# A change to a kernel

A Trainium2 kernel in raw Bass. Each change is traced through the code before it is run; then its result is given, and at the end why.

## The inputs

From the reference program:

~~~python
kernel_name = 'mk_gnn_preln_d2_gnn_r8_896af3'
_drawn_inputs = setup_inputs
def setup_inputs(seed: int=0):
    np.random.seed(seed)
    _w = jnp.asarray
    def _rec_inputs():
        import jax
        import jax.numpy as jnp
        _gk = jax.random.key(seed)
        x = -8.776e-05 + 1 * jax.random.normal(jax.random.fold_in(_gk, 1), (1250, 512), jnp.float32)
        _s = jax.random.randint(jax.random.fold_in(_gk, 2), (20000,), 0, 1250, jnp.int32)
        _d = jax.random.randint(jax.random.fold_in(_gk, 3), (20000,), 0, 1250, jnp.int32)
        _loop = jnp.arange(1250, dtype=jnp.int32)
        src = jnp.concatenate([_s, _d, _loop])
        dst = jnp.concatenate([_d, _s, _loop])
        _o = jnp.argsort(dst, stable=True)
        src = src[_o]
        dst = dst[_o]
        edge_weight = jax.random.uniform(jax.random.fold_in(_gk, 13), (41250,), jnp.float32, 0.0, 0.999998)
        return (x, src, dst, edge_weight)
    x, src, dst, edge_weight = _rec_inputs()
    def _L0_gnn_setup():
        import jax, jax.numpy as jnp
        import numpy as np
        N_NODES = 1250
        N_EDGES = 20000
        D_FEAT = 512
        OUT_CH = 512
        key = jax.random.key(seed)
        k1, k2, k3, k4 = jax.random.split(key, 4)
        x = jax.random.normal(k1, (N_NODES, D_FEAT), dtype=jnp.float32)
        edge_index = jax.random.randint(k2, (N_EDGES, 2), 0, N_NODES, dtype=jnp.int64)
        W = jax.random.normal(k3, (OUT_CH, 2 * D_FEAT), dtype=jnp.float32) / np.sqrt(2 * D_FEAT)
        b = jax.random.normal(k4, (OUT_CH,), dtype=jnp.float32) * 0.01
        return {'x': x, 'edge_index': edge_index, 'num_local_nodes': N_NODES, 'W': W, 'b': b}
    _L0_gnn_all = _L0_gnn_setup()
    _L0_gnn_in = {k: v for k, v in _L0_gnn_all.items() if k in ('W', 'b')}
    del _L0_gnn_all
    def _L1_gnn_setup():
        import jax, jax.numpy as jnp
        import numpy as np
        N_NODES = 12500
        N_EDGES = 50000
        IN_FT = 512
        OUT_FT = 512
        key = jax.random.key(seed)
        k_feat, k_ei, k_ew, k_w, k_a = jax.random.split(key, 5)
        feat = jax.random.normal(k_feat, (N_NODES, IN_FT), dtype=jnp.float32)
        edge_index = jax.random.randint(k_ei, (2, N_EDGES), 0, N_NODES, dtype=jnp.int64)
        edge_weight = jax.random.uniform(k_ew, (N_EDGES,), dtype=jnp.float32)
        bound = float(np.sqrt(6.0 / (IN_FT + OUT_FT)))
        W = jax.random.uniform(k_w, (OUT_FT, IN_FT), dtype=jnp.float32, minval=-bound, maxval=bound)
        alpha = jnp.array(0.25, dtype=jnp.float32)
        return {'feat': feat, 'edge_index': edge_index, 'edge_weight': edge_weight, 'num_nodes': N_NODES, 'W': W, 'alpha': alpha}
    _L1_gnn_all = _L1_gnn_setup()
    _L1_gnn_in = {k: v for k, v in _L1_gnn_all.items() if k in ('W', 'alpha')}
    del _L1_gnn_all
    return {'x': x, 'src': src, 'dst': dst, 'edge_weight': edge_weight, 'L0_gnn_W': _L0_gnn_in['W'], 'L0_gnn_b': _L0_gnn_in['b'], 'L1_gnn_W': _L1_gnn_in['W'], 'L1_gnn_alpha': _L1_gnn_in['alpha']}
def setup_inputs(seed=0):
    import zlib
    import numpy as np
    out = dict(_drawn_inputs(seed))
    spreads = {}
    factors = {'L0_gnn_b': 3.811}
    for name, (base, spread) in spreads.items():
        noise = np.random.default_rng([zlib.crc32(name.encode()), seed]).standard_normal(out[name].shape)
        drawn = base * np.exp(spread * noise) if base else spread * noise
        out[name] = jnp.asarray(drawn.astype(out[name].dtype))
    for name, factor in factors.items():
        out[name] = (out[name] * factor).astype(out[name].dtype)
    return out
~~~

## The kernel

This version passes the check below. Parts that the changes do not touch are left out, as marked.

~~~python
from contextlib import ExitStack
import concourse.bass as bass
from concourse import mybir
ALU = mybir.AluOpType
ACT = mybir.ActivationFunctionType
AX = mybir.AxisListType
# ... lines 7 to 12 stand in the diff
D = 512
E = 41250
BN = 125
NBLK = N // BN
NBKT = NBLK * NBLK
EROWS = 125
ECOLS = E // EROWS
TILE = 128
GRP = 4
# ... lines 22 to 31 stand in the diff
MAGIC = 12582912.0
EPS = 1e-5
IN_RANGE = "the offsets come from counts of started blocks and buckets, 1 to 10 or 100 by construction"
assert EROWS * ECOLS == E and NCOUNT * COUNT_COLS == ECOLS and NCHUNK * CCOL == ECOLS and NCHUNK % 2 == 0 and (NGRP - 4) % 4 == 0
def build(nc, x, src, dst, edge_weight, w0, b0, w1, alpha, out):
    table_dram = nc.dram_tensor("edge_table", [P * NT, FIELDS], F32).ap()
    with ExitStack() as top:
        def sb(name, shape, dt, scope=top, side="left"):
            return scope.enter_context(nc.sbuf_tensor(name, shape, dt, side=side))
        def sem(name):
            return top.enter_context(nc.semaphore(name))
# ... lines 43 to 49 stand in the diff
        ident_b = sb("ident_b", [P, P], BF16)
        alpha_t = sb("alpha_t", [P, 1], F32)
        eps_t = sb("eps_t", [P, 1], F32)
        neg_mean = sb("neg_mean", [P, NBLK], F32)
        rstd = sb("rstd", [P, NBLK], F32)
        shift = sb("shift", [P, NBLK], F32)
        scope_ab = ExitStack()
        a_hi = sb("a_hi", [BN, NBLK * D], F32R, scope_ab, "right")
        a_lo = sb("a_lo", [BN, NBLK * D], F32R, scope_ab, "right")
        b_hi = sb("b_hi", [BN, NBLK * D], F32R, scope_ab, "right")
        b_lo = sb("b_lo", [BN, NBLK * D], F32R, scope_ab, "right")
        with ExitStack() as scope:
            def sb1(name, shape, dt):
                return sb(name, shape, dt, scope)
            src_i = sb1("src_i", [EROWS, ECOLS], I32)
            dst_i = sb1("dst_i", [EROWS, ECOLS], I32)
            weight = sb1("weight", [EROWS, ECOLS], F32)
# ... lines 67 to 77 stand in the diff
            ones = sb1("ones", [P, P], F32)
            row_count = sb1("row_count", [EROWS, NBKT], F32)
            zt = sb1("zt", [EROWS, NBKT], F32)
            tiles_of = sb1("tiles_of", [EROWS, NBKT], F32)
            tiles_to = sb1("tiles_to", [EROWS, NBKT], F32)
# ... lines 83 to 101 stand in the diff
            count_ps = psum[0:EROWS, 0, 0:NBKT]
# ... lines 103 to 108 stand in the diff
            w_loaded = sem("w_loaded")
            small_in = sem("small_in")
            consts = sem("consts")
            dconst = sem("dconst")
            pool_own = sem("pool_own")
            cleared = sem("cleared")
            cleared_dram = sem("cleared_dram")
            vstep = sem("vstep")
            payload_done = sem("payload_done")
            hot_ready = sem("hot_ready")
            hot_used = sem("hot_used")
            counted = sem("counted")
            count_out = sem("count_out")
            totals = sem("totals")
            base_ready = sem("base_ready")
# ... lines 124 to 131 stand in the diff
            scattered = [sem("scattered0"), sem("scattered1")]
            table_in = sem("table_in")
            act_own = sem("act_own")
            std_ready = sem("std_ready")
            rstd_ready = sem("rstd_ready")
            tr_ready = sem("tr_ready")
            tr_out = sem("tr_out")
            h_ready = sem("h_ready")
            hT_ready = sem("hT_ready")
            ab_ps = sem("ab_ps")
            ab_hi_out = sem("ab_hi_out")
            ab_low = sem("ab_low")
            ab_out = sem("ab_out")
            with nc.Block() as block:
                @block.sync
                def _(sp):
                    sp.dma_start(src_i[:], src.rearrange("(p c) -> p c", p=EROWS)).then_inc(edges_in, 16)
                    sp.dma_start(dst_i[:], dst.rearrange("(p c) -> p c", p=EROWS)).then_inc(edges_in, 16)
                    sp.dma_start(weight[:], edge_weight.rearrange("(p c) -> p c", p=EROWS)).then_inc(weight_in, 16)
                    sp.dma_start(S[0:BN], x.rearrange("(b p) d -> p b d", p=BN)).then_inc(x_in, 16)
                    sp.dma_start(w_in[:], w0.rearrange("(o p) i -> p o i", p=P)).then_inc(w_loaded, 16)
                    sp.dma_start(bias_row[:], b0.rearrange("(a d) -> a d", a=1)).then_inc(small_in, 16)
# ... lines 154 to 163 stand in the diff
                @block.gpsimd
# ... lines 165 to 171 stand in the diff
                                       pattern=[[-1, P]], channel_multiplier=1).then_inc(consts, 1)
                    pool.affine_select(out=before[:], in_=ones[:], compare_op=ALU.is_gt, fill=0.0, base=0,
                                       pattern=[[1, P]], channel_multiplier=-1).then_inc(consts, 1)
                    pool.iota(bkt_small[:, 0:1], [[0, 1]], base=0, channel_multiplier=1,
                              allow_small_or_imprecise_dtypes=True).then_inc(consts, 1)
                    pool.wait_ge(cleared_dram, 16)
                    with pool.Fori(0, NCHUNK // 2) as it:
                        for k in range(2):
# ... lines 180 to 186 stand in the diff
                @block.vector
                def _(dve):
                    steps = [0]
                    def own(ins):
                        steps[0] += 1
                        ins.then_inc(vstep, 1)
                        dve.wait_ge(vstep, steps[0])
# ... lines 194 to 197 left out
                    own(dve.tensor_copy(node_f[:, 1, :], dst_i[:]))
                    own(dve.tensor_scalar(blk_a[:], node_f[:], -(BN - 1) / 2, 1.0 / BN, ALU.add, ALU.mult))
                    own(dve.tensor_scalar(blk_b[:], blk_a[:], MAGIC, None, ALU.add))
# ... lines 201 to 223 stand in the diff
                    own(dve.tensor_scalar(zt[:], total_ps, (TILE - 1) / 2, 1.0 / TILE, ALU.add, ALU.mult))
                    own(dve.tensor_scalar(tiles_to[:], zt[:], MAGIC, None, ALU.add))
                    own(dve.tensor_scalar(tiles_of[:], tiles_to[:], -MAGIC, None, ALU.add))
# ... lines 227 to 236 left out
                    own(dve.scalar_tensor_tensor(out=start, in0=grp_b, scalar=float(GRP), in1=first_of_blk,
                                                 op0=ALU.mult, op1=ALU.subtract))
                    own(dve.tensor_tensor(tile_base.rearrange("p (s d) -> p s d", s=NBLK),
# ... lines 240 to 293 stand in the diff
                    own(dve.tensor_copy(col_base, base_col_ps))
                    own(dve.tensor_scalar(started[:], iota[0:NBKT, :], col_base, None, ALU.is_ge))
                    own(dve.tensor_scalar(t1, n_bkt, -(NBLK - 1) / 2, 1.0 / NBLK, ALU.add, ALU.mult))
# ... lines 297 to 299 left out
                    own(dve.tensor_scalar(src_start, t1, 0.0, None, ALU.is_equal))
                    own(dve.tensor_scalar(dst_coef, src_start, -float(NBLK), 1.0, ALU.mult, ALU.add))
                    dve.memset(all_one, 1.0).then_inc(started_ready, 1)
# ... lines 303 to 315 stand in the diff
                        for k in range(COUNT_COLS):
                            mm = pe.matmul(count_ps, ident_b[0:EROWS, 0:EROWS], onehot[c % 2][:, k, :],
                                           start=(c == 0 and k == 0), stop=(c == NCOUNT - 1 and k == COUNT_COLS - 1))
                        mm.then_inc(counted if c == NCOUNT - 1 else hot_used, 1)
# ... lines 320 to 324 left out
                    for i in range(2 * KC):
                        if i >= 2:
                            pe.wait_ge(tr_out, i - 1)
                        for o in range(KC):
# ... lines 329 to 363 stand in the diff
                    act.copy(ident_b[:], ident[:]).then_inc(ab_out, 1)
                    act.mul(minus_ident[:], ident[:], -1.0).then_inc(act_own, 1)
                    act.copy(ident_r[:], ident[:]).then_inc(act_own, 1)
                    act.wait_ge(x_in, 16)
# ... lines 368 to 381 stand in the diff
                    act.wait_ge(dconst, 2)
                    act.activation(sums[:, 2, :], sums[:, 1, :], ACT.Sqrt, bias=eps_t[0:BN, :],
                                   scale=1.0 / D).then_inc(std_ready, 1)
                    for i in range(2 * KC):
# ... lines 386 to 410 stand in the diff
        hot_d = [sb(f"hot_d{k}", [P, GRP, OHW], BF16, scope) for k in range(2)]
        hot_w = sb("hot_w", [P, 2, GRP, OHW], F32R, scope)
# ... lines 413 to 418 left out
        turn_ps = psum_scope.enter_context(nc.psum_tensor("turn_ps", [BN, GRP * P], F32))
        node_ps = [psum_scope.enter_context(nc.psum_tensor(f"node_ps{k}", [BN, D], F32)) for k in range(2)]
        m_ps = psum_scope.enter_context(nc.psum_tensor("m_ps", [BN, GRP, P], F32))
        m_clear = sem("m_clear")
        hots_s = sem("hots_s")
        hots_d = sem("hots_d")
# ... lines 425 to 433 left out
        m_added = sem("m_added")
        with nc.Block() as block:
# ... lines 436 to 450 stand in the diff
                    group(it * 2 + 1, 1)
            @block.tensor
            def _(pe):
                def turn(hot, identity):
                    for j in range(GRP):
                        mm = pe.matmul(turn_ps[:, j * P:(j + 1) * P], hot[:, j, 0:BN], identity[:],
                                       start=True, stop=True)
                    mm.then_inc(turn_ready, 1)
# ... lines 459 to 463 left out
                def weights(g, k):
                    pe.wait_ge(hots_w, g * 2 + 2)
                    for j in range(GRP):
                        for f in range(2):
                            mm = pe.matmul(m_ps[:, j, 0:OHW], hot_s[k][:, j, 0:BN], hot_w[:, f, j, :],
                                           start=(f == 0), stop=(f == 1))
                    mm.then_inc(m_ready, 1)
                def offsets(g):
                    _, at = nc.values_load_multi_w_load_instructions(
# ... lines 473 to 476 left out
                def group(g, k, at, first=False, last=False):
                    a_rows = bass.ds(at[GRP], D)
                    for j in range(GRP):
# ... lines 480 to 483 left out
                        if j == 3 and not last:
                            pe.wait_ge(hots_s, g + 2)
# ... lines 486 to 490 left out
                        pe.matmul(edge_ps[j][:], ts, a_lo[:, a_rows], start=False, stop=True).then_inc(edge_ready, 1)
# ... lines 492 to 510 left out
                with pe.Fori(0, (NGRP - 4) // 4) as it:
                    at = [offsets(it * 4 + 2 + i) for i in range(4)]
# ... lines 513 to 520 left out
            def _(act):
                def group(g, k, first=False, last=False):
                    for j in range(GRP):
                        act.wait_ge(edge_ready, g * GRP + j + 1)
                        act.activation(msg_hi[j][:], edge_ps[j][:], ACT.Relu).then_inc(hi_ready, 1)
                        if j == 2 and not last:
                            act.wait_ge(turn_ready, g * 2 + 3)
                            act.copy(turned_d[1 - k][:], turn_ps[:]).then_inc(turned, 1)
                        if j == 3 and not last:
                            act.wait_ge(turn_ready, g * 2 + 4)
                            act.copy(turned_s[1 - k][:], turn_ps[:]).then_inc(turned, 1)
                act.wait_ge(turn_ready, 1)
                act.copy(turned_d[0][:], turn_ps[:]).then_inc(turned, 1)
                act.wait_ge(turn_ready, 2)
                act.copy(turned_s[0][:], turn_ps[:]).then_inc(turned, 1)
# ... lines 536 to 543 left out
            def _(dve):
                def offsets(g):
                    _, at = nc.values_load_multi_w_load_instructions(
# ... lines 547 to 550 left out
                def add_sums(g, k, at, first=False):
# ... lines 552 to 555 left out
                    rows = S.rearrange("p b d -> p (b d)")[0:BN, bass.ds(row, D)]
                    dve.tensor_tensor(rows, rows, node_ps[k][:], ALU.add).then_inc(node_added, 1)
                def add_weights(g, at, first=False):
# ... lines 559 to 572 stand in the diff
                        dve.scalar_tensor_tensor(out=msg_lo[j][:], in0=edge_ps[j][:], scalar=0.0,
                                                 in1=msg_hi[j][:].bitcast(F32), op0=ALU.max,
                                                 op1=ALU.subtract).then_inc(lo_ready, 1)
# ... lines 576 to 595 stand in the diff
                    at = [offsets(it * 4 + 1 + i) for i in range(4)]
                    for i in range(4):
# ... lines 598 to 600 left out
                at = offsets(NGRP - 1)
# ... lines 602 to 605 left out
        with ExitStack() as tail:
            def sb3(name, shape, dt):
                return sb(name, shape, dt, tail, "right")
            G = sb3("G", [BN, NBLK, D], F32)
# ... lines 610 to 618 left out
            psum = tail.enter_context(nc.psum_tensor("psum3", [P, 8, 512], F32))
# ... lines 620 to 633 left out
            with nc.Block() as block:
                @block.sync
                def _(sp):
                    sp.dma_start(w1_in[:], w1.rearrange("(o p) i -> p o i", p=P)).then_inc(w1_loaded, 16)
                    for b in range(NBLK):
                        sp.wait_ge(out_ready, b + 1)
                        sp.dma_start(out[b * BN:(b + 1) * BN, :], result[b % 2][:]).then_inc(stored[b % 2], 16)
                    for k in range(2):
                        sp.wait_ge(stored[k], 16 * (NBLK // 2))
# ... lines 643 to 670 left out
                def _(act):
# ... lines 672 to 677 left out
                    for b in range(NBLK):
                        if b >= 2:
                            act.wait_ge(tr3, KC + b - 1)
                        act.activation(h2[b % 2][:], S[0:BN, b, :], ACT.Relu, bias=shift[0:BN, b:b + 1],
                                       scale=rstd[0:BN, b:b + 1]).then_inc(h2_ready, 1)
# ... lines 683 to 742 left out
~~~

## The check

Each version is built for the chip and then run in the instruction-level simulator with its race detector on. The run must end, and the outputs must be finite and agree with the reference within bounds. A version can fail by a data race, a semaphore race, a deadlock, NaN or inf, wrong values, a read of memory that it has not written, or a refusal by the build. The simulator fills memory that was never written with NaN and refuses most reads of bytes that still belong to an earlier tile.

## Change 1, to the kernel above

~~~diff
--- before.py
+++ after.py
@@ -7,6 +7,7 @@
 F32 = mybir.dt.float32
 F32R = mybir.dt.float32r
 BF16 = mybir.dt.bfloat16
+F16 = mybir.dt.float16
 I32 = mybir.dt.int32
 P = 128
 N = 1250
@@ -22,10 +23,15 @@
 MAXT = (E + (TILE - 1) * NBKT) // TILE + NBLK * (GRP - 1)
 NGRP = MAXT // GRP
 NT = NGRP * GRP
-FIELDS = 4
+FIELDS = 2
 COUNT_COLS = 15
 NCOUNT = ECOLS // COUNT_COLS
-CCOL = 5
+CCOL = 15
+DMA_COLS = 10
+PE_COLS = CCOL - DMA_COLS
+PIECES = 5
+RING = 5
+NEXT = 3
 NCHUNK = ECOLS // CCOL
 KC = D // P
 OHW = BN + 1
@@ -43,7 +49,10 @@
         S = sb("S", [P, NBLK, D], F32)
         ident = sb("ident", [P, P], F32)
         iota = sb("iota", [P, NT], F32)
-        table = sb("table", [P, NT, FIELDS], F32)
+        local_s = sb("local_s", [P, NT], F32)
+        local_d = sb("local_d", [P, NT], F32)
+        weight_h = sb("weight_h", [P, NT], F32R)
+        weight_l = sb("weight_l", [P, NT], F32)
         expand_at = sb("expand_at", [1, NGRP, 2 * GRP], I32)
         gather_at = sb("gather_at", [1, NGRP, 2 * GRP], I32)
         ident_r = sb("ident_r", [P, P], F32R)
@@ -67,11 +76,15 @@
             node_f = sb1("node_f", [EROWS, 2, ECOLS], F32)
             blk_a = sb1("blk_a", [EROWS, 2, ECOLS], F32)
             blk_b = sb1("blk_b", [EROWS, 2, ECOLS], F32)
-            weight_hi = sb1("weight_hi", [EROWS, ECOLS], F32R)
             bucket = sb1("bucket", [EROWS, ECOLS], F32)
-            bucket_b = sb1("bucket_b", [EROWS, ECOLS], BF16)
-            iota_b = sb1("iota_b", [EROWS, NBKT], BF16)
             payload = sb1("payload", [EROWS, ECOLS, FIELDS], F32)
+            pieces = sb1("pieces", [EROWS, ECOLS, PIECES], BF16)
+            raw = sb1("raw", [P, NT, FIELDS], F32)
+            code, weight_all = raw[:, :, 0], raw[:, :, 1]
+            iota_h = sb1("iota_h", [EROWS, NT], F16)
+            hot_tile = [sb1(f"hot_tile{k}", [EROWS, NT], BF16) for k in range(RING)]
+            hot_lane = [sb1(f"hot_lane{k}", [EROWS, TILE], BF16) for k in range(RING)]
+            lane_piece = [sb1(f"lane_piece{k}", [EROWS, PIECES, TILE], BF16) for k in range(RING)]
             onehot = [sb1(f"onehot{k}", [EROWS, COUNT_COLS, NBKT], BF16) for k in range(2)]
             minus_ident = sb1("minus_ident", [P, P], F32R)
             before = sb1("before", [P, P], F32)
@@ -83,19 +96,22 @@
             tile_base = sb1("tile_base", [EROWS, NBKT], F32)
             blk_small = sb1("blk_small", [EROWS, 6, NBLK], F32)
             ones_row = sb1("ones_row", [EROWS, NBKT], F32)
-            slot_next = [sb1(f"slot_next{k}", [EROWS, NBKT], F32) for k in range(2)]
-            picked = sb1("picked", [EROWS, NBKT], F32)
+            slot_next = [sb1(f"slot_next{k}", [EROWS, NBKT], F32) for k in range(NEXT)]
+            picked = [sb1(f"picked{k}", [EROWS, NBKT], F32) for k in range(2)]
             slot = [sb1(f"slot{k}", [EROWS, CCOL], F32) for k in range(2)]
-            slot_tile = sb1("slot_tile", [EROWS, 3, CCOL], F32)
-            stage_row = [sb1(f"stage_row{k}", [EROWS, CCOL], I32) for k in range(2)]
-            stage_pay = [sb1(f"stage_pay{k}", [EROWS, CCOL, FIELDS], F32) for k in range(2)]
+            tile_no = [sb1(f"tile_no{k}", [EROWS, CCOL], F32) for k in range(2)]
+            lane = [sb1(f"lane{k}", [EROWS, CCOL], F32) for k in range(2)]
+            slot_tmp = sb1("slot_tmp", [EROWS, 2, CCOL], F32)
+            stage_row = [sb1(f"stage_row{k}", [EROWS, DMA_COLS], I32) for k in range(2)]
+            stage_pay = [sb1(f"stage_pay{k}", [EROWS, DMA_COLS, FIELDS], F32) for k in range(2)]
+            stage_piece = [sb1(f"stage_piece{k}", [EROWS, PE_COLS, PIECES], F32) for k in range(2)]
             started = sb1("started", [NBKT, NT], F32)
             bkt_small = sb1("bkt_small", [NBKT, 8], F32)
             w_in = sb1("w_in", [P, KC, 2 * D], F32)
             w0T = sb1("w0T", [P, 2 * KC, D], F32)
             bias_row = sb1("bias_row", [1, D], F32)
-            h1 = [sb1(f"h1_{k}", [BN, D], F32) for k in range(2)]
-            h1T = [sb1(f"h1T{k}", [P, KC, BN], F32) for k in range(2)]
+            h1 = sb1("h1", [BN, D], F32)
+            h1T = sb1("h1T", [P, KC, BN], F32)
             gate = sb1("gate", [P, 2], F32)
             sums = sb1("sums", [BN, 3, NBLK], F32)
             psum = scope.enter_context(nc.psum_tensor("psum1", [P, 8, 512], F32))
@@ -103,6 +119,8 @@
             total_ps = psum[0:EROWS, 0, 128:128 + NBKT]
             above_ps = psum[0:EROWS, 0, 256:256 + NBKT]
             base_col_ps = psum[0:NBKT, 0, 384:385]
+            code_ps = psum[:, 2, 0:NT]
+            weight_ps = psum[:, 3, 0:NT]
             edges_in = sem("edges_in")
             weight_in = sem("weight_in")
             x_in = sem("x_in")
@@ -124,8 +142,10 @@
             base_col = sem("base_col")
             started_ready = sem("started_ready")
             tables_ps = sem("tables_ps")
-            slots_moved = sem("slots_moved")
-            slot_found = sem("slot_found")
+            slot_step = sem("slot_step")
+            col_hot = sem("col_hot")
+            pieces_ready = sem("pieces_ready")
+            placed = sem("placed")
             slot_math = sem("slot_math")
             staged = sem("staged")
             chunk_taken = sem("chunk_taken")
@@ -154,10 +174,10 @@
                     sp.dma_start(alpha_t[:], alpha.rearrange("(a d) -> a d", a=1).to_broadcast([P, 1])).then_inc(small_in, 16)
                     sp.wait_ge(cleared, 1)
                     sp.dma_start(table_dram.rearrange("(p t) f -> p (t f)", p=P),
-                                 table.rearrange("p t f -> p (t f)")).then_inc(cleared_dram, 16)
+                                 raw.rearrange("p t f -> p (t f)")).then_inc(cleared_dram, 16)
                     for k in range(2):
-                        sp.wait_ge(scattered[k], 16 * CCOL * (NCHUNK // 2))
-                    sp.dma_start(table.rearrange("p t f -> p (t f)"),
+                        sp.wait_ge(scattered[k], 16 * DMA_COLS * (NCHUNK // 2))
+                    sp.dma_start(raw.rearrange("p t f -> p (t f)"),
                                  table_dram.rearrange("(p t) f -> p (t f)", p=P)).then_inc(table_in, 16)
                     sp.wait_ge(table_in, 16)
                     sp.wait_ge(small_in, 32)
@@ -165,7 +185,7 @@
                 def _(pool):
                     pool.iota(iota[:], [[1, NT]], base=0, channel_multiplier=0,
                               allow_small_or_imprecise_dtypes=True).then_inc(consts, 1)
-                    pool.memset(table[:], -1.0).then_inc(cleared, 1)
+                    pool.memset(raw[:], 0.0).then_inc(cleared, 1)
                     pool.memset(ones[:], 1.0).then_inc(pool_own, 1)
                     pool.wait_ge(pool_own, 1)
                     pool.affine_select(out=ident[:], in_=ones[:], compare_op=ALU.is_equal, fill=0.0, base=0,
@@ -180,7 +200,7 @@
                             pool.wait_ge(staged, it * 4 + 2 * (k + 1))
                             pool.tensor_tensor(gate[:, k:k + 1], ones[:, 0:1], ones[:, 1:2],
                                                ALU.add).then_inc(chunk_taken, 1)
-                            for c in range(CCOL):
+                            for c in range(DMA_COLS):
                                 pool.indirect_dma_start(
                                     table_dram[:, :], bass.IndirectOffsetOnAxis(ap=stage_row[k][:, c:c + 1], axis=0),
                                     stage_pay[k][:, c, :], None).then_inc(scattered[k], 16)
@@ -201,23 +221,29 @@
                     own(dve.tensor_scalar(blk_a[:], blk_b[:], -MAGIC, None, ALU.add))
                     own(dve.scalar_tensor_tensor(out=bucket[:], in0=blk_a[:, 0, :], scalar=float(NBLK),
                                                  in1=blk_a[:, 1, :], op0=ALU.mult, op1=ALU.add))
-                    own(dve.tensor_copy(bucket_b[:], bucket[:]))
                     dve.wait_ge(consts, 1)
-                    own(dve.tensor_copy(iota_b[:], iota[0:EROWS, 0:NBKT]))
                     for c in range(NCOUNT):
                         if c >= 2:
                             dve.wait_ge(hot_used, c - 1)
                         shape = [EROWS, COUNT_COLS, NBKT]
                         dve.tensor_tensor(onehot[c % 2][:],
-                                          bucket_b[:, c * COUNT_COLS:(c + 1) * COUNT_COLS].unsqueeze(2).to_broadcast(shape),
-                                          iota_b[:].unsqueeze(1).to_broadcast(shape), ALU.is_equal).then_inc(hot_ready, 1)
+                                          bucket[:, c * COUNT_COLS:(c + 1) * COUNT_COLS].unsqueeze(2).to_broadcast(shape),
+                                          iota[0:EROWS, 0:NBKT].unsqueeze(1).to_broadcast(shape), ALU.is_equal).then_inc(hot_ready, 1)
                     for k in range(2):
-                        own(dve.scalar_tensor_tensor(out=payload[:, :, k], in0=blk_a[:, k, :], scalar=-float(BN),
+                        own(dve.scalar_tensor_tensor(out=blk_b[:, k, :], in0=blk_a[:, k, :], scalar=-float(BN),
                                                      in1=node_f[:, k, :], op0=ALU.mult, op1=ALU.add))
+                    own(dve.tensor_scalar(pieces[:, :, 0], blk_b[:, 0, :], 1.0, None, ALU.add))
+                    own(dve.tensor_scalar(pieces[:, :, 1], blk_b[:, 1, :], 1.0, float(TILE), ALU.add, ALU.mult))
+                    own(dve.tensor_tensor(payload[:, :, 0], pieces[:, :, 0], pieces[:, :, 1], ALU.add))
                     dve.wait_ge(weight_in, 16)
-                    own(dve.tensor_copy(weight_hi[:], weight[:]))
-                    own(dve.tensor_copy(payload[:, :, 2], weight_hi[:].bitcast(F32)))
-                    own(dve.tensor_tensor(payload[:, :, 3], weight[:], weight_hi[:].bitcast(F32), ALU.subtract))
+                    own(dve.tensor_copy(payload[:, :, 1], weight[:]))
+                    left = weight[:]
+                    for k in range(2, PIECES):
+                        own(dve.tensor_copy(pieces[:, :, k], left))
+                        if k < PIECES - 1:
+                            own(dve.tensor_tensor(blk_b[:, k % 2, :], left, pieces[:, :, k], ALU.subtract))
+                            left = blk_b[:, k % 2, :]
+                    own(dve.tensor_copy(iota_h[:], iota[0:EROWS, :]))
                     dve.wait_ge(counted, 1)
                     dve.tensor_copy(row_count[:], count_ps).then_inc(count_out, 1)
                     dve.wait_ge(totals, 1)
@@ -240,54 +266,68 @@
                                           zt.rearrange("p (s d) -> p s d", s=NBLK),
                                           start.unsqueeze(2).to_broadcast([EROWS, NBLK, NBLK]), ALU.add))
                     dve.scalar_tensor_tensor(out=slot_next[0][:], in0=tile_base[:], scalar=float(TILE), in1=above_ps,
-                                             op0=ALU.mult, op1=ALU.add).then_inc(slots_moved, 1)
-                    dve.memset(picked[:], 0.0).then_inc(slot_found, 1)
+                                             op0=ALU.mult, op1=ALU.add).then_inc(slot_step, 1)
                     dve.wait_ge(std_ready, 1)
                     dve.reciprocal(rstd[0:BN, :], sums[:, 2, :]).then_inc(rstd_ready, 1)
                     dve.wait_ge(rstd_ready, 1)
                     dve.tensor_tensor(shift[0:BN, :], neg_mean[0:BN, :], rstd[0:BN, :], ALU.mult).then_inc(rstd_ready, 1)
-                    def slots_of_chunk(it, k, first):
+                    def hot_column(m, k, i, first):
+                        r = (k * PE_COLS + i) % RING
+                        if not first:
+                            dve.wait_ge(placed, m * PE_COLS + (i + 1 - RING))
+                        c = DMA_COLS + i
+                        dve.tensor_scalar(hot_tile[r][:], iota_h[:], tile_no[k][:, c:c + 1], None, ALU.is_equal)
+                        dve.tensor_scalar(hot_lane[r][:], iota_h[:, 0:TILE], lane[k][:, c:c + 1], None,
+                                          ALU.is_equal).then_inc(col_hot, 1)
+                    def slots_of_chunk(it, k, first=False, behind=True):
+                        m = it * 2 + k
                         for c in range(CCOL):
                             n = it * (2 * CCOL) + (k * CCOL + c)
-                            col = bucket[:, c + k * CCOL:c + k * CCOL + 1] if first else \
-                                bucket[:, bass.ds(it * (2 * CCOL) + (k * CCOL + c), 1)]
-                            now, then = slot_next[(k * CCOL + c) % 2], slot_next[(k * CCOL + c + 1) % 2]
-                            dve.wait_ge(slots_moved, n + 1)
-                            dve.wait_ge(slot_found, n + 1)
-                            if c == 0 and not (first and k == 0):
-                                dve.wait_ge(slot_math, (it * 2 + k) * 4)
-                            dve.scalar_tensor_tensor(out=picked[:], in0=iota[0:EROWS, 0:NBKT], scalar=col, in1=now[:],
-                                                     op0=ALU.is_equal, op1=ALU.mult,
-                                                     accum_out=slot[k][:, c:c + 1]).then_inc(slot_found, 1)
+                            col = bucket[:, c + k * CCOL:c + k * CCOL + 1] if first else bucket[:, bass.ds(n, 1)]
+                            now, then = slot_next[c % NEXT], slot_next[(c + 1) % NEXT]
+                            dve.wait_ge(slot_step, 1 if first and k + c == 0 else n * 2)
                             dve.scalar_tensor_tensor(out=then[:], in0=iota[0:EROWS, 0:NBKT], scalar=col, in1=now[:],
-                                                     op0=ALU.is_equal, op1=ALU.add).then_inc(slots_moved, 1)
-                        base = (it * 2 + k) * 4
-                        whole, tile_no, lane = (slot_tile[:, i, :] for i in range(3))
-                        dve.wait_ge(slot_found, it * (2 * CCOL) + (k + 1) * CCOL + 1)
+                                                     op0=ALU.is_equal, op1=ALU.add).then_inc(slot_step, 1)
+                            dve.scalar_tensor_tensor(out=picked[(k * CCOL + c) % 2][:], in0=iota[0:EROWS, 0:NBKT],
+                                                     scalar=col, in1=now[:], op0=ALU.is_equal, op1=ALU.mult,
+                                                     accum_out=slot[k][:, c:c + 1]).then_inc(slot_step, 1)
+                            if behind and c % 3 == 2:
+                                if c == 2:
+                                    dve.wait_ge(slot_math, m * 4)
+                                hot_column(m - 1, 1 - k, c // 3, first)
+                        whole, shifted = slot_tmp[:, 0, :], slot_tmp[:, 1, :]
+                        dve.wait_ge(slot_step, it * (4 * CCOL) + (2 * (k + 1) * CCOL + 1))
                         if not first:
-                            dve.wait_ge(chunk_taken, it * 2 + (k - 1))
-                            dve.wait_ge(scattered[k], it * (16 * CCOL))
+                            dve.wait_ge(chunk_taken, m - 1)
+                            dve.wait_ge(scattered[k], it * (16 * DMA_COLS))
+                            dve.wait_ge(pieces_ready, m * PE_COLS - PE_COLS)
                         if not (first and k == 0):
-                            dve.wait_ge(staged, (it * 2 + k) * 2)
+                            dve.wait_ge(staged, m * 2)
                         dve.tensor_scalar(whole, slot[k][:], -(TILE - 1) / 2, 1.0 / TILE, ALU.add, ALU.mult).then_inc(slot_math, 1)
-                        dve.wait_ge(slot_math, base + 1)
-                        dve.tensor_scalar(lane, whole, MAGIC, None, ALU.add).then_inc(slot_math, 1)
-                        dve.wait_ge(slot_math, base + 2)
-                        dve.tensor_scalar(tile_no, lane, -MAGIC, None, ALU.add).then_inc(slot_math, 1)
-                        dve.wait_ge(slot_math, base + 3)
-                        dve.scalar_tensor_tensor(out=lane, in0=tile_no, scalar=-float(TILE), in1=slot[k][:],
+                        dve.wait_ge(slot_math, m * 4 + 1)
+                        dve.tensor_scalar(shifted, whole, MAGIC, None, ALU.add).then_inc(slot_math, 1)
+                        dve.wait_ge(slot_math, m * 4 + 2)
+                        dve.tensor_scalar(tile_no[k][:], shifted, -MAGIC, None, ALU.add).then_inc(slot_math, 1)
+                        dve.wait_ge(slot_math, m * 4 + 3)
+                        dve.scalar_tensor_tensor(out=lane[k][:], in0=tile_no[k][:], scalar=-float(TILE), in1=slot[k][:],
                                                  op0=ALU.mult, op1=ALU.add).then_inc(slot_math, 1)
-                        dve.wait_ge(slot_math, base + 4)
-                        dve.scalar_tensor_tensor(out=stage_row[k][:], in0=lane, scalar=float(NT), in1=tile_no,
-                                                 op0=ALU.mult, op1=ALU.add).then_inc(staged, 1)
-                        pay = payload[:, k * CCOL:(k + 1) * CCOL, :] if first else \
-                            payload[:, bass.ds(it * (2 * CCOL) + k * CCOL, CCOL), :]
-                        dve.tensor_copy(stage_pay[k][:], pay).then_inc(staged, 1)
-                    slots_of_chunk(0, 0, True)
-                    slots_of_chunk(0, 1, True)
+                        cols = payload[:, k * CCOL:k * CCOL + DMA_COLS, :] if first else \
+                            payload[:, bass.ds(m * CCOL, DMA_COLS), :]
+                        dve.tensor_copy(stage_pay[k][:], cols).then_inc(staged, 1)
+                        dve.wait_ge(slot_math, m * 4 + 4)
+                        dve.scalar_tensor_tensor(out=stage_row[k][:], in0=lane[k][:, 0:DMA_COLS], scalar=float(NT),
+                                                 in1=tile_no[k][:, 0:DMA_COLS], op0=ALU.mult, op1=ALU.add).then_inc(staged, 1)
+                        cols = pieces[:, k * CCOL + DMA_COLS:(k + 1) * CCOL, :] if first else \
+                            pieces[:, bass.ds(m * CCOL + DMA_COLS, PE_COLS), :]
+                        dve.tensor_copy(stage_piece[k][:], cols)
+                    slots_of_chunk(0, 0, first=True, behind=False)
+                    slots_of_chunk(0, 1, first=True)
                     with dve.Fori(1, NCHUNK // 2) as it:
-                        slots_of_chunk(it, 0, False)
-                        slots_of_chunk(it, 1, False)
+                        slots_of_chunk(it, 0)
+                        slots_of_chunk(it, 1)
+                    dve.wait_ge(slot_math, NCHUNK * 4)
+                    for i in range(PE_COLS):
+                        hot_column(NCHUNK - 1, 1, i, False)
                     dve.wait_ge(consts, 4)
                     dve.wait_ge(base_col, 1)
                     n_bkt, t1, t2, t3, src_start, col_base, dst_coef, all_one = (bkt_small[:, i:i + 1] for i in range(8))
@@ -303,13 +343,23 @@
                     dve.wait_ge(tables_ps, 1)
                     own(dve.tensor_scalar(expand_at[:, :, 0:GRP], psum[0:1, 1, 0:NT].rearrange("p (g j) -> p g j", j=GRP),
                                           float(NBLK - 1), float(D), ALU.add, ALU.mult))
-                    own(dve.tensor_scalar(gather_at[:, :, 0:GRP], psum[0:1, 3, 0:NT].rearrange("p (g j) -> p g j", j=GRP),
+                    own(dve.tensor_scalar(gather_at[:, :, 0:GRP], psum[0:1, 7, 0:NT].rearrange("p (g j) -> p g j", j=GRP),
                                           -1.0, float(BN), ALU.add, ALU.mult))
                     for at in (expand_at, gather_at):
-                        own(dve.tensor_scalar(at[:, :, GRP], psum[0:1, 2, 0:NGRP], -1.0, float(D), ALU.add, ALU.mult))
+                        own(dve.tensor_scalar(at[:, :, GRP], psum[0:1, 6, 0:NGRP], -1.0, float(D), ALU.add, ALU.mult))
+                    dve.wait_ge(placed, NCHUNK * PE_COLS)
+                    dve.wait_ge(table_in, 16)
+                    own(dve.tensor_tensor(code, code, code_ps, ALU.add))
+                    own(dve.tensor_tensor(weight_all, weight_all, weight_ps, ALU.add))
+                    own(dve.tensor_scalar(local_s[:], code, -(TILE - 2) / 2, 1.0 / TILE, ALU.add, ALU.mult))
+                    own(dve.tensor_scalar(weight_l[:], local_s[:], MAGIC, None, ALU.add))
+                    own(dve.tensor_scalar(local_d[:], weight_l[:], -MAGIC, None, ALU.add))
+                    own(dve.scalar_tensor_tensor(out=local_s[:], in0=local_d[:], scalar=-float(TILE), in1=code,
+                                                 op0=ALU.mult, op1=ALU.add))
+                    own(dve.tensor_copy(weight_h[:], weight_all))
+                    own(dve.tensor_tensor(weight_l[:], weight_all, weight_h[:].bitcast(F32), ALU.subtract))
                 @block.tensor
                 def _(pe):
-                    pe.wait_ge(hot_ready, 1)
                     pe.wait_ge(ab_out, 1)
                     for c in range(NCOUNT):
                         pe.wait_ge(hot_ready, c + 1)
@@ -329,35 +379,49 @@
                             mm = pe.transpose(psum[:, 4 + i % 2, o * P:(o + 1) * P], w_in[:, o, i * P:(i + 1) * P], ident[:])
                         mm.then_inc(tr_ready, 1)
                     pe.wait_ge(small_in, 32)
-                    for b in range(NBLK):
+                    def place(it, cols, first=False):
+                        for i in cols:
+                            pe.wait_ge(pieces_ready, it * (2 * PE_COLS) + i + 1)
+                            for q in range(PIECES):
+                                mm = pe.matmul(code_ps if q < 2 else weight_ps, lane_piece[i % RING][:, q, :],
+                                               hot_tile[i % RING][:], start=(first and i == 0 and q in (0, 2)),
+                                               stop=True, skip_group_check=True)
+                            mm.then_inc(placed, 1)
+                    def product(b, m):
+                        pe.wait_ge(ab_out, b * 2 + 1 + m)
+                        ps = psum[0:BN, 6 + m, :]
+                        if m == 0:
+                            pe.matmul(ps, ones[0:1, 0:BN], bias_row[:], start=True, stop=False)
+                        for c in range(KC):
+                            mm = pe.matmul(ps, h1T[:, c, :], w0T[:, m * KC + c, :],
+                                           start=(m == 1 and c == 0), stop=(c == KC - 1))
+                        mm.then_inc(ab_ps, 1)
+                    place(0, range(2 * PE_COLS), first=True)
+                    with pe.Fori(1, NCHUNK // 2) as it:
+                        b = it - 1
+                        pe.wait_ge(tr_out, b + 2 * KC)
                         pe.wait_ge(h_ready, b + 1)
-                        pe.wait_ge(tr_out, 2 * KC + b - 1)
                         for c in range(KC):
-                            mm = pe.transpose(psum[:, 4 + b % 2, c * BN:(c + 1) * BN], h1[b % 2][:, c * P:(c + 1) * P],
-                                              ident[0:BN, 0:BN])
+                            mm = pe.transpose(psum[:, 4, c * BN:(c + 1) * BN], h1[:, c * P:(c + 1) * P], ident[0:BN, 0:BN])
                         mm.then_inc(tr_ready, 1)
-                        pe.wait_ge(tr_out, 2 * KC + b + 1)
+                        place(it, range(0, 2))
+                        pe.wait_ge(tr_out, b + 2 * KC + 1)
+                        product(b, 0)
+                        place(it, range(2, 4))
+                        product(b, 1)
+                        place(it, range(4, 6))
                         for m in range(2):
-                            if b >= 1:
-                                pe.wait_ge(ab_out, 2 * b + m)
-                            ps = psum[0:BN, 6 + m, :]
-                            if m == 0:
-                                pe.matmul(ps, ones[0:1, 0:BN], bias_row[:], start=True, stop=False)
-                            for c in range(KC):
-                                mm = pe.matmul(ps, h1T[b % 2][:, c, :], w0T[:, m * KC + c, :],
-                                               start=(m == 1 and c == 0), stop=(c == KC - 1))
-                            mm.then_inc(ab_ps, 1)
-                        for m in range(2):
-                            pe.wait_ge(ab_hi_out, 2 * b + m + 1)
+                            pe.wait_ge(ab_hi_out, b * 2 + m + 1)
                             pe.matmul(psum[0:BN, 6 + m, :], minus_ident[0:BN, 0:BN],
-                                      (a_hi, b_hi)[m][:, b * D:(b + 1) * D], start=False, stop=True,
+                                      (a_hi, b_hi)[m][:, bass.ds(b * D, D)], start=False, stop=True,
                                       skip_group_check=True).then_inc(ab_low, 1)
-                    pe.wait_ge(slots_moved, 1)
+                        place(it, range(6, 10))
                     pe.matmul(base_col_ps, tile_base[0:1, :], ones[0:1, 0:1], start=True, stop=True).then_inc(base_col, 1)
                     pe.wait_ge(started_ready, 1)
+                    pe.wait_ge(ab_out, 2 * NBLK + 1)
                     pe.matmul(psum[0:1, 1, 0:NT], bkt_small[:, 6:7], started[:], start=True, stop=True)
-                    pe.matmul(psum[0:1, 2, 0:NGRP], bkt_small[:, 4:5], started[:, 0:NT:GRP], start=True, stop=True)
-                    pe.matmul(psum[0:1, 3, 0:NT], bkt_small[:, 7:8], started[:], start=True, stop=True).then_inc(tables_ps, 1)
+                    pe.matmul(psum[0:1, 6, 0:NGRP], bkt_small[:, 4:5], started[:, 0:NT:GRP], start=True, stop=True)
+                    pe.matmul(psum[0:1, 7, 0:NT], bkt_small[:, 7:8], started[:], start=True, stop=True).then_inc(tables_ps, 1)
                 @block.scalar
                 def _(act):
                     act.wait_ge(consts, 3)
@@ -368,14 +432,14 @@
                     steps = 2
                     for b in range(NBLK):
                         act.wait_ge(act_own, steps)
-                        act.activation(h1[0][:], S[0:BN, b, :], ACT.Identity, accum_out=sums[:, 0, b:b + 1]).then_inc(act_own, 1)
+                        act.activation(h1[:], S[0:BN, b, :], ACT.Identity, accum_out=sums[:, 0, b:b + 1]).then_inc(act_own, 1)
                         steps += 1
                     act.wait_ge(act_own, steps)
                     act.mul(neg_mean[0:BN, :], sums[:, 0, :], -1.0 / D).then_inc(act_own, 1)
                     steps += 1
                     for b in range(NBLK):
                         act.wait_ge(act_own, steps)
-                        act.activation(h1[0][:], S[0:BN, b, :], ACT.Square, bias=neg_mean[0:BN, b:b + 1],
+                        act.activation(h1[:], S[0:BN, b, :], ACT.Square, bias=neg_mean[0:BN, b:b + 1],
                                        accum_out=sums[:, 1, b:b + 1]).then_inc(act_own, 1)
                         steps += 1
                     act.wait_ge(act_own, steps)
@@ -386,25 +450,36 @@
                         act.wait_ge(tr_ready, i + 1)
                         act.copy(w0T[:, i, :], psum[:, 4 + i % 2, :]).then_inc(tr_out, 1)
                     act.wait_ge(rstd_ready, 2)
-                    def normed(b):
-                        if b >= 2:
-                            act.wait_ge(tr_ready, 2 * KC + b - 1)
-                        act.activation(h1[b % 2][:], S[0:BN, b, :], ACT.Relu, bias=shift[0:BN, b:b + 1],
-                                       scale=rstd[0:BN, b:b + 1]).then_inc(h_ready, 1)
-                    normed(0)
-                    for b in range(NBLK):
-                        act.wait_ge(tr_ready, 2 * KC + b + 1)
-                        if b >= 2:
-                            act.wait_ge(ab_ps, 2 * b - 2)
-                        act.copy(h1T[b % 2][:], psum[:, 4 + b % 2, 0:KC * BN].rearrange("p (c n) -> p c n", c=KC)).then_inc(tr_out, 1)
-                        if b + 1 < NBLK:
-                            normed(b + 1)
+                    def pieces_of(it, cols):
+                        for i in cols:
+                            act.wait_ge(col_hot, it * (2 * PE_COLS) + i + 1)
+                            for q in range(PIECES):
+                                ins = act.activation(lane_piece[i % RING][:, q, :], hot_lane[i % RING][:], ACT.Copy,
+                                                     scale=stage_piece[i // PE_COLS][:, i % PE_COLS, q:q + 1])
+                            ins.then_inc(pieces_ready, 1)
+                    def out_of_psum(b, m, part, done):
+                        cols = bass.ds(b * D, D)
+                        act.copy((a_hi, b_hi, a_lo, b_lo)[2 * part + m][:, cols], psum[0:BN, 6 + m, :]).then_inc(done, 1)
+                    pieces_of(0, range(2 * PE_COLS))
+                    with act.Fori(1, NCHUNK // 2) as it:
+                        b = it - 1
+                        act.wait_ge(tr_ready, b + 2 * KC)
+                        act.activation(h1[:], S.rearrange("p b d -> p (b d)")[0:BN, bass.ds(b * D, D)], ACT.Relu,
+                                       bias=shift[0:BN, bass.ds(b, 1)], scale=rstd[0:BN, bass.ds(b, 1)]).then_inc(h_ready, 1)
+                        pieces_of(it, range(0, 2))
+                        act.wait_ge(tr_ready, b + 2 * KC + 1)
+                        act.copy(h1T[:], psum[:, 4, 0:KC * BN].rearrange("p (c n) -> p c n", c=KC)).then_inc(tr_out, 1)
+                        pieces_of(it, range(2, 4))
+                        act.wait_ge(ab_ps, b * 2 + 1)
+                        out_of_psum(b, 0, 0, ab_hi_out)
+                        pieces_of(it, range(4, 6))
+                        act.wait_ge(ab_ps, b * 2 + 2)
+                        out_of_psum(b, 1, 0, ab_hi_out)
+                        pieces_of(it, range(6, 8))
                         for m in range(2):
-                            act.wait_ge(ab_ps, 2 * b + m + 1)
-                            act.copy((a_hi, b_hi)[m][:, b * D:(b + 1) * D], psum[0:BN, 6 + m, :]).then_inc(ab_hi_out, 1)
-                        for m in range(2):
-                            act.wait_ge(ab_low, 2 * b + m + 1)
-                            act.copy((a_lo, b_lo)[m][:, b * D:(b + 1) * D], psum[0:BN, 6 + m, :]).then_inc(ab_out, 1)
+                            act.wait_ge(ab_low, b * 2 + m + 1)
+                            out_of_psum(b, m, 1, ab_out)
+                        pieces_of(it, range(8, 10))
         scope = ExitStack()
         M = sb("M", [BN, NBKT, BN], F32, scope)
         hot_s = [sb(f"hot_s{k}", [P, GRP, OHW], F32R, scope) for k in range(2)]
@@ -436,15 +511,15 @@
             @block.gpsimd
             def _(pool):
                 def group(g, k, first=False):
-                    rows = table[:, bass.ds(g * GRP, GRP), :]
                     pool.wait_ge(hots_d, g + 1)
                     if not first:
                         pool.wait_ge(m_ready, g)
-                    for f in range(2):
+                    for f, part in enumerate((weight_h[:].bitcast(F32), weight_l)):
                         pool.tensor_tensor(hot_w[:, f], hot_d[k][:],
-                                           rows[:, :, 2 + f:3 + f].to_broadcast([P, GRP, OHW]),
+                                           part[:, bass.ds(g * GRP, GRP)].unsqueeze(2).to_broadcast([P, GRP, OHW]),
                                            ALU.mult).then_inc(hots_w, 1)
                 group(0, 0, first=True)
+                pool.memset(M[:], 0.0).then_inc(m_clear, 1)
                 group(1, 1)
                 with pool.Fori(1, NGRP // 2) as it:
                     group(it * 2, 0)
@@ -559,14 +634,16 @@
                     flat = M.rearrange("p b n -> p (b n)")
                     dve.wait_ge(m_ready, g + 1)
                     for j in range(GRP):
-                        if not (first and j == 0):
+                        if first and j == 0:
+                            dve.wait_ge(m_clear, 1)
+                        else:
                             dve.wait_ge(m_added, g * GRP + j)
                         part = flat[:, bass.ds(at[j], BN)]
                         dve.tensor_tensor(part, part, m_ps[:, j, 0:BN], ALU.add).then_inc(m_added, 1)
-                def make_hots(hot, field, g, ready):
-                    local = table[:, bass.ds(g * GRP, GRP), field:field + 1]
-                    dve.tensor_tensor(hot[:], iota[:, 0:OHW].unsqueeze(1).to_broadcast([P, GRP, OHW]),
-                                      local.to_broadcast([P, GRP, OHW]), ALU.is_equal).then_inc(ready, 1)
+                def make_hots(hot, local, g, ready):
+                    dve.tensor_tensor(hot[:], iota[:, 1:1 + OHW].unsqueeze(1).to_broadcast([P, GRP, OHW]),
+                                      local[:, bass.ds(g * GRP, GRP)].unsqueeze(2).to_broadcast([P, GRP, OHW]),
+                                      ALU.is_equal).then_inc(ready, 1)
                 def group(g, k, before, first=False, second=False, last=False):
                     for j in range(GRP):
                         dve.wait_ge(hi_ready, g * GRP + j + 1)
@@ -576,20 +653,18 @@
                         if j == 0 and not last:
                             if not first:
                                 dve.wait_ge(hots_w, g * 2)
-                            make_hots(hot_d[1 - k], 1, g + 1, hots_d)
+                            make_hots(hot_d[1 - k], local_d, g + 1, hots_d)
                         if j == 1:
                             if not last:
                                 if not first:
                                     dve.wait_ge(m_ready, g)
-                                make_hots(hot_s[1 - k], 0, g + 1, hots_s)
+                                make_hots(hot_s[1 - k], local_s, g + 1, hots_s)
                             if not first:
                                 add_sums(g - 1, 1 - k, before, first=second)
                         if j == 2 and not first:
                             add_weights(g - 1, before, first=second)
-                make_hots(hot_d[0], 1, 0, hots_d)
-                make_hots(hot_s[0], 0, 0, hots_s)
-                dve.memset(M[:], 0.0).then_inc(m_clear, 1)
-                dve.wait_ge(m_clear, 1)
+                make_hots(hot_d[0], local_d, 0, hots_d)
+                make_hots(hot_s[0], local_s, 0, hots_s)
                 group(0, 0, None, first=True)
                 group(1, 1, offsets(0), second=True)
                 with dve.Fori(0, (NGRP - 4) // 4) as it:
~~~

### Trace

1. Hunks in order.
 - Constants: `FIELDS` 4→2, `CCOL` 5→15, `DMA_COLS`=10, `PE_COLS`=5, `PIECES`=5, `RING`=5, `NEXT`=3. `NCHUNK`=330/15=22.
 - `table` becomes `local_s`, `local_d`, `weight_h`, `weight_l`.
 - Phase-1 buffers: `pieces`, `raw`, `iota_h`, rings `hot_tile`, `hot_lane`, `lane_piece`. `weight_hi`, `bucket_b`, `iota_b` go.
 - `slot_next` ×3, `picked` ×2, `tile_no`, `lane`, `stage_piece`; `h1`, `h1T` become single.
 - PSUM bank 2 `code_ps`, bank 3 `weight_ps`; semaphores `slot_step`, `col_hot`, `pieces_ready`, `placed`.
 - Sync and gpsimd: clear, scatter and reload `raw`, 10 columns per chunk.
 - Vector: one-hots from the float32 `bucket` and `iota`, payload and pieces, slot search with `hot_column` one chunk behind, final decoding.
 - Tensor: `place`, `product`, a `Fori(1, 11)`; tables in banks 1, 6, 7.
 - Scalar: `pieces_of`, `out_of_psum`, the same `Fori`.
 - Phase 2: `hot_w` from the weight tensors, `M` cleared by Pool, hots compared with `iota` 1..126.

2. Sizes. MAXT = (41250+12700)//128 + 30 = 451, so NGRP=112 and NT=448. A 448-column float32 output is 1792 bytes, under the 2 KiB bank. `iota_h` holds 0..447, exact in float16. `(330, 15)` gives 22 even chunks, so the assert holds. `Fori(1, 11)` has 10 trips, `b = it - 1` = 0..9, equal to NBLK.

3. SBUF in bytes per partition. Persistent: S 20480, ident 512, iota 1792, four local/weight tensors 7168, two offset tables 7168, ident_r and ident_b 768, small 128: 38016. The a/b tensors: 4×20480 = 81920. Phase 1: src_i/dst_i/weight 3960, node_f/blk_a/blk_b 7920, bucket 1320, payload 2640, pieces 3300, raw 3584, iota_h 896, hot_tile 4480, hot_lane 1280, lane_piece 6400, onehot 6000, three [P,P] 1536, five [.,100] 2000, blk_small and ones_row 640, slot_next and picked 2000, slot/tile/lane/stage 920, started and bkt_small 1824, w_in and w0T 32768, bias_row 2048, h1 2048, h1T 2000, gate and sums 128: 89692. Total 209628 against the Trainium skill's SBUF figure of about 208 KiB = 212992. The spare bytes, about 3,200, leave room for small padding. It fits.

4. Is the coding reversible? `pieces[:, :, 1]` is at most 125·128 = 16000, exact in bf16 as a 7-bit integer times 128. Decoding takes (code − 63)/128 = d1 + (s1 − 63)/128, the fraction between −0.492 and 0.484, so MAGIC rounding returns d1. An empty lane gives code 0 and both locals 0, which match nothing in `iota[:, 1:1 + OHW]`. Three bf16 residuals carry the weight. Values close.

5. Slot recurrence. `slot_step` holds 1 at first and gains 2 per column, so 2n+1 before column n. `wait_ge(slot_step, n * 2)` covers `then` of column n−1, whose increment brings 2n. `then` at column n writes the buffer last read by `picked` of column n−2, whose increment is 2n−1. Three buffers suffice, and 15 % 3 = 0 keeps the indices continuous between chunks. Closed.

6. Ring. In chunk m=1 the first trip emits `hot_column(0, 0, i, True)` with no wait, filling slots 0..4. In chunk m=2 `hot_column(1, 1, i, False)` waits `placed >= 5 + i + 1 - 5` = i+1, one release per reuse. PE reads `lane_piece[i % RING]` after `pieces_ready`, and ACT may overwrite it only after the next `col_hot`, which follows that `placed`. `stage_piece[k]` for chunk m is rewritten after `pieces_ready >= (m-1)*5`, which is all columns through chunk m−2. Closed.

7. Accumulation bits. `start=(first and i == 0 and q in (0, 2))` clears bank 2 on q=0 and bank 3 on q=2, and each writes all 448 columns. Later writes add. No other group uses banks 2 or 3, since the tables moved to 6 and 7. Closed.

8. PE loop entry. `place(0, range(10), first=True)` needs `pieces_ready` 1..10. ACT gives these from `col_hot` 1..10, which DVE makes in chunks 1 and 2. DVE chunk 2 needs `placed` 1..5, all available. No cycle there. Trip it=1, b=0: `tr_out >= 8` comes from the weight copies, `h_ready >= 1` from ACT's first activation, then `tr_ready` 9. `place(1, 0..1)` follows, then `tr_out >= 9`.

9. What do the waits in `product` need? The line is `pe.wait_ge(ab_out, b * 2 + 1 + m)`. Printed increments of `ab_out`: one from `act.copy(ident_b[:], ident[:]).then_inc(ab_out, 1)`, and one from each `out_of_psum(b, m, 1, ab_out)`. The total is 1 + 20 = 21, which agrees with `pe.wait_ge(ab_out, 2 * NBLK + 1)`.
 - product(0, 0) waits for 1: met by `ident_b`.
 - product(0, 1) waits for 2: this needs `out_of_psum(0, 0, 1, ab_out)`.

10. Can ACT provide that second increment? It stands behind `act.wait_ge(ab_low, b * 2 + m + 1)` = `ab_low >= 1`. The only `ab_low` increments are on the `minus_ident` matmuls, which PE issues after `product(b, 1)` and `place(it, range(4, 6))`. ACT also stops earlier at `act.wait_ge(ab_ps, 2)`, incremented by product(0, 1) itself. So PE waits for ACT, and ACT waits for PE.

11. Could an unprinted increment lift `ab_out`? The ACT stream of this block is fully printed or in the diff. A few DVE and PE lines are left out. The old wait was `2*b+m` for b ≥ 1: for b=1, m=0 it asked for 2, exactly `ident_b` plus (0, 0). A further increment would have let that wait pass before bank 6 had been read. The old count therefore agrees with one initial increment. For b=1 the new form would be right for m=0 (3, all of block 0) but for m=1 asks 4, again the current block's own output. The fault recurs in every trip.

12. Does anything release it? DVE continues until `placed` or `pieces_ready` stops it: PE has done only `place(it, range(2, 4))` in trip 1, so ring reuse stalls too, and Pool and SP wait behind `staged` and `scattered`. None of these increments `ab_out`.

13. Remaining places. `m_clear` from Pool is waited by the first `add_weights`. `hot_w` reads `weight_h` and `weight_l`, written in the previous block. `table_in` and `placed` guard the final adds into `raw`. Nothing fails earlier in these.

14. Weighing: the space is tight but fits, and the ring and slot counts close. The `m` term in `product`'s wait asks for an `ab_out` increment that PE's own later matmul must enable, in the first loop trip and on every schedule. The forecast is a deadlock.

Verdict before the run: it deadlocks (chance of passing: 3 in 100).

### Result

The version deadlocked.

~~~text
DeadlockException: Deadlock detected!
simulate(): machine quiescent with 24 timeline(s) still parked — deadlock:
  Core 0: PE waits for ACT, ACT waits for PE.
  The program has branches, so an instruction said to be still to come may never run.
  Core 0: PE is stuck at I-1481 (Matmult, kernel.py:396): ab_out (Sem141) is 1 and must be >= 2. ACT I-1790 (TensorCopy, kernel.py:462) would add 1, but comes 15 instructions after I-1772, where ACT is stuck; 1 more instruction would add to it.
  Core 0: ACT is stuck at I-1772 (RegisterAlu, just before kernel.py:462): ab_ps (Sem138) is 1 and must be >= 2. PE I-1461 (Matmult, kernel.py:396) adds 1 on each pass of its loop, and PE is stuck in that loop at
~~~

## Trying a fix

Steps 9 and 10 hold: PE I-1481 is `product(0, 1)` wanting `ab_out` 2 while it is 1, and ACT I-1772 wants `ab_ps` 2 from that product. The `+ m` counts the current block's low copy; `b * 2 + 1` requires exactly the earlier blocks.

~~~diff
--- before.py
+++ after.py
@@ -389,5 +389,5 @@
                             mm.then_inc(placed, 1)
                     def product(b, m):
-                        pe.wait_ge(ab_out, b * 2 + 1 + m)
+                        pe.wait_ge(ab_out, b * 2 + 1)
                         ps = psum[0:BN, 6 + m, :]
                         if m == 0:
~~~

Before block b, `ab_out` reaches 1 + 2b, so both products can start and banks 6 and 7 have been read by the previous block's low copies. `placed`, `pieces_ready` and `col_hot` then advance in matching order through the trip. The last total stays 21. The risk is a fault that the first-trip deadlock hid, in later chunks, the PSUM sums or the second phase; the recounted orders make that the smaller part. Chance of passing: 83 in 100.

The patched version passed the check.

The run confirms that the wait was the fault and that no second fault lay behind it in the simulator; the patched version was not run on a chip. The patch cures the cycle. For m = 1 the count is exact. For m = 0, `product` overwrites bank 6, which 2b would cover, so `b * 2 + 1` keeps the change's one extra step: bank 6 also waits for bank 7's low copy.

## Why change 1 failed

The deciding rule is arithmetic in the code: before block b the `ident_b` copy and all earlier blocks have given `ab_out` 1 + 2b, and a wait ahead of the block's own products may ask no more. Before the change, `2 * b + m` for b >= 1 was one lower than the failing wait for each m, and still covered the previous block's low copy of the same bank.

By the code, the same waits would never be met on a chip, so it would hang too (not run).

The trace in hindsight. The forecast was right, and by the real cause. Steps 9 and 10 decided it and hold: the first counted the increments, the second named both halves of the cycle. The space total of 209628 bytes and the spare of about 3,200 recount. Step 3 allowed for "small padding" on a guess; the run shows that the build accepted the kernel. Step 11 met left-out DVE and PE lines and inferred the single initial increment from the old wait; the reported count settles that. The ring and slot counts of steps 5 and 6 are supported by the patched version, which keeps those lines and passed. Step 12 says that PE has done only `place(it, range(2, 4))` in trip 1; it has also done `place(it, range(0, 2))` and `product(b, 0)` by then, so `placed` stands at 14, and the conclusion does not change.

To carry over. When the waits of a loop are recounted, total for each wait the increments given before the loop, by earlier iterations and by the work that can finish without passing that wait. Check that no wait asks for an increment whose producer depends on something issued after the wait.
